# A change to a kernel

A Trainium2 kernel in raw Bass. Each change is traced through the code before it is run; then its result is given, and at the end why.

## The inputs

From the reference program:

~~~python
kernel_name = 'mk_recurrent_d1_jaxref_r4_8a5df0'
~~~

The reference program's inputs, by name, type and shape:

~~~text
L0_attn_hidden_states: float32 [8, 512, 512]
L0_attn_Wqkv_w: float32 [4096, 512]
L0_attn_Wqkv_b: float32 [4096]
L0_attn_lambda_q1: float32 [128]
L0_attn_lambda_k1: float32 [128]
L0_attn_lambda_q2: float32 [128]
L0_attn_lambda_k2: float32 [128]
L0_attn_subln_w: float32 [256]
L0_attn_out_w: float32 [512, 2048]
L0_attn_out_b: float32 [512]
L0_ffn_weight: float32 [512, 512]
L0_ffn_bias: float32 [512]
~~~

## The kernel

This version passes the check below. Parts that the changes do not touch are left out, as marked.

~~~python
import math
from collections import namedtuple
from contextlib import ExitStack
import concourse.bass as bass
from concourse import mybir
F32 = mybir.dt.float32
F16 = mybir.dt.float16
BF16 = mybir.dt.bfloat16
I32 = mybir.dt.int32
ALU = mybir.AluOpType
ACT = mybir.ActivationFunctionType
AX = mybir.AxisListType
MAX_REDUCE = bass.bass_isa.ReduceOp.max
P = 128
B, S, HID = 8, 512, 512
NT = S // P
NC = HID // P
G = 4
CH = 4096
D = 128
E = 2 * D
QC, KC, VC = 0, 16, 24
OC = 16
STEPS = 8
NS = G * STEPS
LAYER = 1
LAMBDA_INIT = 0.8 - 0.6 * math.exp(-0.3 * LAYER)
EPS = 1e-5
HID_ROOT = math.sqrt(HID) * 1.001
EXP_MASK = 0x7F800000
X_SCALE = 16.0
ON_SCALE = 2.0 ** 11
SQ_SCALE = 2.0 ** -4 / ON_SCALE
MASKED = -2.0 ** 126
BIG = 2.0 ** 127
AHEAD = 3
PH = 4 - AHEAD
ROUND = (22 << 23) + (1 << 22)
QUANT = 6
QLINKS = 5
QUANT_AT = {(s + ds, slot): [(k + a, op) for a, op in ops] for s, k in ((1, 0), (3, 2)) for ds, slot, ops in (
    (0, "maxima", [(0, 0), (0, 1), (0, 2), (0, 3)]),
    (0, "projected", [(0, 4), (0, 5), (1, 0), (1, 1), (1, 2), (1, 3)]),
    (1, "projected", [(1, 4), (1, 5)]))}
NORM_AT = {7: range(NT)}
X_STEP = 5
FFN_STEP = 20
W_STEP = STEPS
PROJ_AT = (0, 0, 1, 2, 3, 4, 6, 7)
PROJ = [("k", 0), ("k", 1), ("q", 0), ("q", 1), ("q", 2), ("q", 3), ("v", 0), ("v", 1)]
LAST_PIECES = [[(0, 1), (1, 2), (2, 3), (3, 4), (4, 6), (6, 9), (9, 12), (12, 16)], [(0, 16)]]
LAST_STEP = 3 * STEPS - 2
def schedule(has_prev, has_next):
    steps = [[] for _ in range(NS)]
    for g in (1, 2, 3):
        at = PROJ_AT if g < 3 else (0, 0, 1, 1, 2, 3, 3, 4)
        for s, (kind, j) in zip(at, PROJ):
            steps[(g - 1) * STEPS + s].append((kind, g, j))
    for k in range(NT):
        if has_prev:
            steps[2 * k + 1].append(("out", 0, k))
        first = FFN_STEP + k if has_next else LAST_STEP + 2 * k
        steps[first + 1].append(("ffn", 0, k))
    if has_next:
        last = 3 * STEPS
        for s, (kind, j) in zip(PROJ_AT, PROJ):
            steps[last + s].append((kind, 0, j))
    else:
        pieces = [(k, p) for k in range(NT - 2) for p in range(len(LAST_PIECES[k]))]
        for s, (k, p) in enumerate(pieces):
            steps[LAST_STEP + s].insert(0, ("last", p, k))
    return steps
PROLOGUE = [(kind, 0, j) for kind, j in PROJ]
X_SPLIT = {16: 0, 18: 1, 21: 2, 22: 3}
X_TURN = {21: (0, 1), 22: (2,), 23: (3,)}
Fill = namedtuple("Fill", "kind g j n hi v ffn gate out bank prev")
def plan():
    n = hi = v = ffn = 0
    used, held, bank = [-1, -1], None, 1
    rows = []
    for b in range(-1, B):
        steps = schedule(b > 0, b < B - 1) if b >= 0 else [PROLOGUE]
        for step in steps:
            row = []
            for kind, g, j in step:
                gate = 4 * b + j
                out = 4 * b + (j if kind == "last" else j - NT)
                bank = held if kind == "last" and g else 1 - (bank if held is None else held)
                row.append(Fill(kind, g, j, n, hi, v, ffn, gate, out, bank, used[bank]))
                if kind == "last":
                    held = bank if LAST_PIECES[j][g][1] < OC else None
                used[bank] = n
                n += 1
                hi += kind in ("q", "k")
                v += kind == "v"
                ffn += kind == "ffn"
            rows.append(row)
    end = []
    for k in (NT - 2, NT - 1):
        bank = 1 - bank
        end.append(Fill("out", 0, k, n, 0, 0, 0, 0, (B - 1) * NT + k, bank, used[bank]))
        used[bank] = n
        n += 1
    return rows[0], rows[1:], end
FIRST, PLAN, END = plan()
LAST_FFN = [-1] + [f.n for row in PLAN for f in row if f.kind == "ffn"]
assert len(FIRST) % 2 == 0
NSTEPS = B * NS
def place(n):
    return n // NS, n % NS // STEPS, n % STEPS, (n % STEPS // 2 + 1) * P
def fill_of(kind, b, g, j):
    rows = [FIRST, *PLAN]
    lo = max(0, b * NS + 1 - (NS // 4 if g == 0 and kind in ("q", "k", "v") else 0))
    for row in rows[lo:lo + NS + NS // 4]:
        for f in row:
            if (f.kind, f.g, f.j) == (kind, g, j):
                return f.n
    raise KeyError((kind, b, g, j))
WB = 2 * NC * G
OB = OC * HID // 512
SETUP_BANKS = 4
def setup_order():
    order = [("w", n) for n in range(8)]
    i = 0
    for n in range(8, WB):
        order.append(("w", n))
        if n % 3 == 2 and n >= 14:
            order.append(("fill", i))
            i += 1
    return order + [("fill", m) for m in range(i, len(PROLOGUE))] + [("scores", 0)] + [("o", n) for n in range(OB)] \
        + [("ahead", 0)]
def build(nc, x_d, wqkv_d, bqkv_d, lq1_d, lk1_d, lq2_d, lk2_d, sub_d, ow_d, ob_d, fw_d, fb_d, out_d):
# ... lines 133 to 135 left out
    with ctx:
        def sb(name, shape, dt):
            return ctx.enter_context(nc.sbuf_tensor(name, shape, dt))
        def sem(name):
            return ctx.enter_context(nc.semaphore(name))
        wqkv = sb("wqkv", [P, 2, NC, CH], F16)
        wout = sb("wout", [P, 2, OC, HID], F16)
        wffn = sb("wffn", [P, NC, HID], BF16)
        xT = sb("xT", [P, 2, NC, S], F16)
        heads = sb("heads", [P, 8192], F32)
        qkv = sb("qkv", [P, 8192], F32)
        oT = heads[:].bitcast(F16).rearrange("p (c s t) -> p c s t", s=2, c=OC)
        qkv16 = qkv[:].bitcast(F16).rearrange("p (u n) -> p u n", u=2)
        qT = [qkv16[:, u, 0:4096].rearrange("p (s c t) -> p s c t", s=2, c=4) for u in range(2)]
        kT = [qkv16[:, u, 4096:6144].rearrange("p (s c t) -> p s c t", s=2, c=2) for u in range(2)]
        vv = [qkv16[:, u, 6144:8192].rearrange("p (s k e) -> p s k e", s=2, k=NT) for u in range(2)]
        xin = sb("xin", [P, NT, HID], F32)
        aq = sb("aq", [P, NT, HID], BF16)
        aqT = sb("aqT", [P, NC, P], BF16)
        gate = sb("gate", [P, NT, HID], F32)
        pp = sb("pp", [P, S], F32)
        ph = sb("ph", [P, PH, 2 * S], F16)
        pT = sb("pT", [P, AHEAD, 2 * NT, P], F16)
        on = sb("on", [P, 2, 2, 2, P], F16)
        junk = sb("junk", [P, E], BF16)
        v32 = sb("v32", [P, 2, E], F32)
        res = sb("res", [P, HID], F32)
        xres = sb("xres", [P, HID], F32)
        ident = sb("ident", [P, P], F32)
        mask = sb("mask", [P, S], BF16)
        vbias = sb("vbias", [P, G, E], F32)
        obias = sb("obias", [P, HID], F32)
        fbias = sb("fbias", [P, HID], F32)
        bnat = v32[0:34, 0, 0:P]
        lam4, lam2 = pp, v32[:, 1, :]
        t2 = v32[:].rearrange("p a e -> p (a e)")
        xh = [t[:].bitcast(F16).rearrange("p (s h) -> p s h", s=2) for t in (res, xres)]
        spare = pT[:, 1, :, :].rearrange("p c t -> p (c t)").bitcast(F32)
        bT = spare[:, 0:34]
        babs, bgrp, bound = [spare[:, 64 + 32 * t:96 + 32 * t].rearrange("p (g c) -> p g c", g=G) for t in range(3)]
        amax = sb("amax", [P, G, 8], F32)
        scl = sb("scl", [P, G, 8], F32)
        bsc = sb("bsc", [P, G, 8], F32)
        ssc = sb("ssc", [P, 16], F32)
        small = sb("small", [P, 64], F32)
        neglam, sigma, cout = small[:, 0:1], small[:, 1:2], small[:, 2:3]
        eg = small[:, 4:8]
        subs = small[:, 8:10]
        minushalf = small[:, 10:11]
        eps = small[:, 11:12]
# ... lines 186 to 204 left out
        ps = ctx.enter_context(nc.psum_tensor("ps", [P, 8, 512], F32))
# ... lines 206 to 216 left out
        res_free = sem("res_free")
# ... lines 218 to 245 left out
        oT_done = [sem(f"oT_done{h}") for h in range(2)]
        fill_done = sem("fill_done")
        fill_hi = sem("fill_hi")
        fill_free = sem("fill_free")
# ... lines 250 to 252 left out
        tanh_one = sem("tanh_one")
        gate_done = sem("gate_done")
        gated = sem("gated")
        summed = sem("summed")
        stat1 = sem("stat1")
        stat2 = sem("stat2")
        veps = sem("veps")
        rstd_done = sem("rstd_done")
        centred = sem("centred")
        xn_done = sem("xn_done")
        xh_hi = sem("xh_hi")
        xh_lo = sem("xh_lo")
        xT_done = [sem(f"xT_done{u}") for u in range(2)]
        aT_done = sem("aT_done")
        wT_done = sem("wT_done")
        q_link = sem("q_link")
        step_done = sem("step_done")
        q_added = sem("q_added")
        round_done = sem("round_done")
        q_done = sem("q_done")
        block = ctx.enter_context(nc.Block())
        def wait(eng, s, value):
            if isinstance(value, int) and value <= 0:
                return
            eng.wait_ge(s, value)
        def slot(kind, n):
            t = n if kind == "w" else n + 4
            base = qkv if t < 8 else heads
            return base[:, (t % 8) * 1024:(t % 8 + 1) * 1024].rearrange("p (a n) -> p a n", a=2)
        def setup_bank(m):
            return ps[:, 4 + m % SETUP_BANKS, :]
        def tile_chunk(n):
            g, kind = n // 4, n % 4
            return [KC + 2 * g, QC + 4 * g, QC + 4 * g + 2, VC + 2 * g][kind]
        def chunk_of(kind, g, j):
            return {"q": QC + 4 * g, "k": KC + 2 * g, "v": VC + 2 * g}[kind] + j
        def scol(kind, g, j):
            return {"k": 0, "q": 2, "v": 6}[kind] + (j if kind != "v" else 0)
        def dst(kind, g, j, part):
            return (qT if kind == "q" else kT)[g % 2][:, part, j, :]
        @block.sync
        def _(sp):
            sp.dma_start(bnat[0:32, :], bqkv_d.rearrange("(c p) -> c p", p=P)).then_inc(ld_small, 16)
            sp.dma_start(bnat[32:34, :], sub_d.rearrange("(c p) -> c p", p=P)).then_inc(ld_small, 16)
            def load_w(n):
                c = tile_chunk(n)
                sp.dma_start(slot("w", n), wqkv_d[c * P:(c + 2) * P, :].rearrange("(a p) h -> p a h", p=P))\
                  .then_inc(ld_w[n], 16)
            sp.dma_start(xin[:], x_v[0]).then_inc(ld_x, 16)
            for n, v in enumerate((lq1_d, lk1_d, lq2_d, lk2_d)):
                sp.dma_start(lam4[:, n * D:(n + 1) * D], v.partition_broadcast(P)).then_inc(ld_lam, 16)
            for n in range(4):
                load_w(n)
            sp.dma_start(vbias[:].rearrange("p g e -> p (g e)"),
                         bqkv_d[VC * P:CH].partition_broadcast(P)).then_inc(ld_bias, 16)
            sp.dma_start(obias[:], ob_d.partition_broadcast(P)).then_inc(ld_bias, 16)
            sp.dma_start(fbias[:], fb_d.partition_broadcast(P)).then_inc(ld_bias, 16)
            def transpose_x(n):
                k = n % NT
                sp.wait_ge(xh_lo, n + 1)
                sp.dma_start_transpose(xT[:, :, :, k * P:(k + 1) * P].rearrange("p s a t -> p (s a) t"),
                                       xh[n % 2].rearrange("p s h -> p (s h)")).then_inc(xT_done[n % 2], 16)
            for k in range(NT):
                transpose_x(k)
            for n in range(4, 16):
                load_w(n)
            sp.dma_start(gate[:], fw_d.rearrange("(k p) h -> p k h", p=P)).then_inc(ld_fw, 16)
            for n in range(8):
                sp.wait_ge(su_sq, n // 4 + 2)
                sp.wait_ge(su_pe, 2 * (n + 5))
                nb, half = n // 2, n % 2
                sp.dma_start(slot("o", n), ow_d[nb * P:(nb + 1) * P, half * 1024:(half + 1) * 1024]
                             .rearrange("p (a n) -> p a n", a=2)).then_inc(ld_ow[n], 16)
            def transpose_p(n):
                w = place(n)[3]
                wait(sp, ph_lo, n + 1)
                wait(sp, pv_done, n - AHEAD + 1)
                sp.dma_start_transpose(pT[:, n % AHEAD, 0:2 * w // P, :], ph[:, n % PH, 0:2 * w])\
                  .then_inc(pT_done[n % AHEAD], 16)
            def transpose_o(n):
                b, g, r, _ = place(n)
                i, h = r // 2, r % 2
                wait(sp, on_lo, n + 1)
                if b and g == 0:
                    sp.wait_ge(fill_done, fill_of("out", b, 0, i) + 1)
                c = 4 * g + 2 * h
                sp.dma_start_transpose(oT[:, c:c + 2, :, i * P:(i + 1) * P].rearrange("p c s t -> p (c s) t"),
                                       on[:, h].rearrange("p c s t -> p (c s t)")).then_inc(oT_done[h], 16)
            def residual(b, k):
                sp.dma_start(xres[:], x_v[b, :, k, :]).then_inc(ld_res, 16)
            def store(b, k):
                sp.wait_ge(summed, b * NT + k + 1)
                sp.dma_start(out_v[b, :, k, :], res[:]).then_inc(res_free, 16)
            for n in range(AHEAD - 1):
                transpose_p(n)
            for n in range(NSTEPS):
                b, s = n // NS, n % NS
                if n + AHEAD - 1 < NSTEPS:
                    transpose_p(n + AHEAD - 1)
                if n == NSTEPS - 1:
                    store(b, 0)
                    residual(b, 1)
                if n:
                    transpose_o(n - 1)
                if s == X_STEP and b + 1 < B:
                    sp.wait_ge(q_done, b * NT + 2 * NT if b else NT)
                    sp.dma_start(xin[:], x_v[b + 1]).then_inc(ld_x, 16)
                if b == 0 and W_STEP < s <= W_STEP + NT:
                    k = s - W_STEP - 1
                    sp.wait_ge(q_done, NT + k + 1)
                    sp.dma_start_transpose(wffn[:, :, k * P:(k + 1) * P], gate[:, k, :].bitcast(BF16)[:, 0:HID])\
                      .then_inc(wT_done, 16)
                for k in X_TURN.get(s, ()) if b + 1 < B else ():
                    if k == 0:
                        sp.wait_ge(fill_done, fill_of("v", b, G - 1, 1) + 1)
                    transpose_x((b + 1) * NT + k)
                for f in PLAN[n + 1] if n + 1 < NSTEPS else ():
                    if f.kind == "ffn":
                        sp.wait_ge(q_done, b * NT + (NT if b else 0) + f.j + 1)
                        wait(sp, fill_done, LAST_FFN[f.gate] + 1)
                        sp.dma_start_transpose(aqT[:], aq[:, f.j, :]).then_inc(aT_done, 16)
                if s == 0 and b:
                    for u in range(2):
                        sp.wait_ge(xT_done[u], 16 * (b + 1) * NT // 2)
                    residual(b - 1, 0)
                if b and s in (3, 5, 7, 9):
                    store(b - 1, (s - 3) // 2)
                    if s < 9:
                        residual(b - 1, (s - 1) // 2)
                if b == B - 1 and s == LAST_STEP:
                    residual(b, 0)
            transpose_o(NSTEPS - 1)
            for k in range(1, NT):
                if k > 1:
                    residual(B - 1, k)
                store(B - 1, k)
            sp.wait_ge(res_free, 16 + 16 * B * NT)
        @block.tensor
        def _(pe):
            mm, tr = nc.tensor.matmul, nc.tensor.transpose
            def split3(out, pairs, start=True, stop=True):
                n = len(pairs)
                for j, ((ah, al), (bh, bl)) in enumerate(pairs):
                    mm(out, ah, bh, start=start and j == 0, stop=False)
                    mm(out, ah, bl, start=False, stop=False)
                    last = mm(out, al, bh, start=False, stop=stop and j == n - 1)
                return last
            def fill(f):
                kind, g, j = f.kind, f.g, f.j
                wait(pe, fill_free, f.prev + 1)
                bank = fbank[f.bank]
                if kind in ("q", "k"):
                    c = chunk_of(kind, g, j)
                    ch = slice(c * P, (c + 1) * P)
                    last = split3(bank, [((wqkv[:, 0, a, ch], wqkv[:, 1, a, ch]), (xT[:, 0, a, :], xT[:, 1, a, :]))
                                         for a in range(NC)])
                elif kind == "v":
                    c = chunk_of(kind, g, 0)
                    ch = slice(c * P, (c + 2) * P)
                    for half in range(2):
                        tok = slice((2 * j + half) * P, (2 * j + half + 1) * P)
                        last = split3(bank[:, half * E:(half + 1) * E],
                                      [((xT[:, 0, a, tok], xT[:, 1, a, tok]), (wqkv[:, 0, a, ch], wqkv[:, 1, a, ch]))
                                       for a in range(NC)])
                elif kind == "ffn":
                    for a in range(NC):
                        last = mm(bank, aqT[:, a, :], wffn[:, a, :], start=a == 0, stop=a == NC - 1)
                else:
                    tok = slice(j * P, (j + 1) * P)
                    pairs = [((oT[:, c, 0, tok], oT[:, c, 1, tok]), (wout[:, 0, c, :], wout[:, 1, c, :]))
                             for c in range(OC)]
                    first, end = LAST_PIECES[j][g] if kind == "last" else (0, OC)
                    heads_in = f.out // NT * (G * NT) + j + 1
                    if first < OC - 4:
                        for h in range(2):
                            pe.wait_ge(oT_done[h], 16 * (heads_in + (G - 2) * NT))
                        last = split3(bank, pairs[first:min(end, OC - 4)], start=first == 0, stop=False)
                    if end == OC:
                        for h in range(2):
                            pe.wait_ge(oT_done[h], 16 * (heads_in + (G - 1) * NT))
                        last = split3(bank, pairs[OC - 4:], start=False)
                last.then_inc(fill_done, 1)
            def scores(n):
                b, g, r, w = place(n)
                i, h = r // 2, r % 2
                if r < 2 and n >= 2:
                    pe.wait_ge(fill_free, fill_of("q", b, g, 2 * h + 1) + 1)
                wait(pe, ph_lo, n - 1)
                for m in range(2):
                    q, k = qT[g % 2], kT[g % 2]
                    tok = slice(i * P, w)
                    out = sc_ps[n % 2][:, m, 0:w]
                    qh, ql = q[:, 0, 2 * h + m, tok], q[:, 1, 2 * h + m, tok]
                    mm(out, qh, k[:, 0, m, 0:w], start=True, stop=False)
                    mm(out, qh, k[:, 1, m, 0:w], start=False, stop=False)
                    last = mm(out, ql, k[:, 0, m, 0:w], start=False, stop=True)
                last.then_inc(scores_done, 1)
            def attend(n):
                b, g, r, w = place(n)
                i, u, t = r // 2, n % 2, n % AHEAD
                if r in (0, 4):
                    pe.wait_ge(v_lo, 8 * b + 2 * g + (1 if r == 0 else 2))
                pe.wait_ge(pT_done[t], 16 * (n // AHEAD + 1))
                wait(pe, on_lo, n - 1)
                v = vv[g % 2]
                split3(o_ps[u], [((pT[:, t, k, :], pT[:, t, i + 1 + k, :]), (v[:, 0, k, :], v[:, 1, k, :]))
                                 for k in range(i + 1)]).then_inc(pv_done, 1)
            pe.wait_ge(consts, 10)
            pe.wait_ge(ld_small, 32)
            tr(ps[:, 7, 0:34], bnat, ident[0:34, 0:34]).then_inc(su_bT, 1)
            pe.wait_ge(su_link, 1)
            for kind, n in setup_order():
                if kind == "fill":
                    if n == 0:
                        for u in range(2):
                            pe.wait_ge(xT_done[u], 16 * NT // 2)
                        pe.wait_ge(su_free, 8)
                    fill(FIRST[n])
                    continue
                if kind == "scores":
                    pe.wait_ge(fill_free, len(PROLOGUE) - 4)
                    scores(0)
                    continue
                if kind == "ahead":
                    pe.wait_ge(su_free, WB + OB)
                    pe.wait_ge(fill_free, len(PROLOGUE) - 2)
                    for a in range(1, AHEAD):
                        scores(a)
                    continue
                m = n + (WB if kind == "o" else 0)
                pe.wait_ge((ld_w if kind == "w" else ld_ow)[n // 2], 16)
                wait(pe, su_free, m - (SETUP_BANKS - 1))
                for c in range(4):
                    last = tr(setup_bank(m)[:, c * P:(c + 1) * P], slot(kind, n // 2)[:, n % 2, c * P:(c + 1) * P], ident[:])
                last.then_inc(su_pe, 1)
            for n in range(NSTEPS):
                b, s = n // NS, n % NS
                if n + AHEAD < NSTEPS:
                    scores(n + AHEAD)
                for f in PLAN[n]:
                    if f.kind == "k" and f.g == 0 and f.j == 0:
                        for u in range(2):
                            pe.wait_ge(xT_done[u], 16 * (b + 2) * NT // 2)
                    elif f.kind == "ffn":
                        pe.wait_ge(wT_done, 16 * NT)
                        pe.wait_ge(aT_done, 16 * (f.gate + 1))
                    fill(f)
                attend(n)
            for f in END:
                fill(f)
        @block.scalar
        def _(act):
            run = nc.scalar.activation
            act.wait_ge(su_req, 1)
            run(lamv[:, 2:4], lamv[:, 0:2], ACT.Exp).then_inc(su_exp, 1)
            def square(n):
                t, a = n // 2, n % 2
                act.wait_ge(ld_w[t], 16)
                c, col = tile_chunk(t) + a, 2 * (t % 4) + a
                ins = run(wqkv[:, 0, :, c * P:(c + 1) * P], slot("w", t)[:, a, :].rearrange("p (a n) -> p a n", a=NC),
                          ACT.Square, accum_out=amax[:, t // 4, col:col + 1])
                if n % 8 == 7:
                    ins.then_inc(su_sq, 1)
            def w_high(n):
                t, a = n // 2, n % 2
                act.wait_ge(su_scale, t // 4 + 1)
                act.wait_ge(su_pe, n + 1)
                c, col = tile_chunk(t) + a, 2 * (t % 4) + a
                run(wqkv[:, 0, :, c * P:(c + 1) * P], setup_bank(n).rearrange("p (a n) -> p a n", a=NC),
                    ACT.Copy, scale=scl[:, t // 4, col:col + 1]).then_inc(su_hi, 1)
            def o_square(t):
                act.wait_ge(ld_ow[t], 16)
                nb, c0 = t // 2, t % 2 * 8
                ins = run(wout[:, 0, c0:c0 + 8, nb * P:(nb + 1) * P],
                          slot("o", t).rearrange("p a (c n) -> p (a c) n", n=P), ACT.Square,
                          accum_out=oamax[:, t:t + 1])
                if t == 7:
                    ins.then_inc(su_sq, 1)
            def o_high(n):
                act.wait_ge(su_scale, G + 1)
                act.wait_ge(su_pe, WB + n + 1)
                nb, c0 = n // 4, n % 4 * 4
                v = setup_bank(WB + n).rearrange("p (c e n) -> p e c n", c=2, e=2)
                w = wout[:, 0, c0:c0 + 4, nb * P:(nb + 1) * P].rearrange("p (c e) n -> p e c n", e=2)
                for e in range(2):
                    last = run(w[:, e], v[:, e], ACT.Copy, scale=subs[:, e:e + 1])
                last.then_inc(su_hi, 1)
            def fill(f):
                kind, g, j, n = f.kind, f.g, f.j, f.n
                bank = fbank[f.bank]
                if kind in ("q", "k"):
                    act.wait_ge(fill_done, n + 1)
                    run(dst(kind, g, j, 0), bank, ACT.Identity, bias=bsc[:, g, scol(kind, g, j):scol(kind, g, j) + 1])\
                        .then_inc(fill_hi, 1)
                elif kind == "v":
                    act.wait_ge(fill_free, n + 1)
                    run(vv[g % 2][:, 0, 2 * j:2 * j + 2, :], v32[:], ACT.Copy).then_inc(v_hi, 1)
                elif kind == "ffn":
                    act.wait_ge(fill_free, n + 1)
                    wait(act, gate_done, f.gate)
                    wait(act, v_lo, f.v)
                    run(t2, gate[:, j, :], ACT.Tanh, scale=0.5).then_inc(tanh_done, 1)
            def exps(n):
                u, w = n % 2, place(n)[3]
                wait(act, eps_done, n - 5)
                for a, m in enumerate((1, 0)):
                    act.wait_ge(max_done, 2 * n + a + 1)
                    sc = sc_ps[u][:, m, 0:w]
                    if m == 0:
                        wait(act, comb_done, n)
                    run(sc if m else pp[:, 0:w], sc, ACT.Exp, bias=ebias[:, u, m:m + 1], scale=-1.0,
                        accum_out=psum_l[:, n % 6, m:m + 1]).then_inc(exp_done, 1)
            def p_hi(n):
                u, w = n % 2, place(n)[3]
                act.wait_ge(comb_done, n + 1)
                if n >= PH:
                    act.wait_ge(pT_done[(n - PH) % AHEAD], 16 * ((n - PH) // AHEAD + 1))
                run(ph[:, n % PH, 0:w], sc_ps[u][:, 1, 0:w], ACT.Copy, scale=sigma).then_inc(ph_hi, 1)
            def square_o(n):
                act.wait_ge(pv_done, n + 1)
                run(junk[:], o_ps[n % 2], ACT.Square, scale=SQ_SCALE, accum_out=sumsq[:, n % 2:n % 2 + 1])\
                    .then_inc(sq_done, 1)
            def normalised(n):
                h = n % 2
                act.wait_ge(norm_done, n + 1)
                wait(act, oT_done[h], 16 * (n // 2))
                run(on[:, h, :, 0, :], o_ps[h].rearrange("p (c t) -> p c t", c=2), ACT.Copy,
                    scale=norm[:, n % 6, 1:2]).then_inc(on_hi, 1)
            def x_hi(n):
                act.wait_ge(xn_done, n + 1)
                if n >= 2:
                    act.wait_ge(xT_done[n % 2], 16 * (n // 2))
                if n % NT == 0 and n:
                    act.wait_ge(res_free, 16 + 16 * (n - NT))
                    act.wait_ge(q_done, 2 * NT)
                run(xh[n % 2][:, 0, :], xin[:, n % NT, :], ACT.Copy, scale=X_SCALE).then_inc(xh_hi, 1)
            for n in range(4):
                square(n)
            for k in range(NT):
                x_hi(k)
            for n in range(4, 8):
                square(n)
            for kind, n in setup_order():
                if kind == "fill":
                    fill(FIRST[n])
                elif kind == "w":
                    if n >= WB - 8:
                        o_square(n - (WB - 8))
# ... lines 601 to 612 left out
            def layer_norm(k, n):
                act.wait_ge(centred, n + 1)
                run(xin[:, k, :], xin[:, k, :], ACT.Identity, scale=rstd[:, n % NT, 1:2], bias=rstd[:, n % NT, 2:3])\
                    .then_inc(xn_done, 1)
            for n in range(NSTEPS):
                b, s = n // NS, n % NS
                late = n and any(f.kind == "out" for f in PLAN[n - 1])
                if n and not late:
                    square_o(n - 1)
                if n + AHEAD - 1 < NSTEPS:
                    p_hi(n + AHEAD - 1)
                if late:
# ... lines 625 to 638 left out
        def _(dve):
            ts, tt, stt = nc.vector.tensor_scalar, nc.vector.tensor_tensor, nc.vector.scalar_tensor_tensor
            links = [0]
            def link(ins):
                links[0] += 1
                ins.then_inc(su_link, 1)
                dve.wait_ge(su_link, links[0])
            def power_scale(out, value, power, done=None):
                link(ts(value, value, 2.0 ** -30, None, ALU.max))
                link(ts(value.bitcast(I32), value.bitcast(I32), EXP_MASK, None, ALU.bitwise_and))
                last = ts(out.bitcast(I32), value.bitcast(I32), -1.0, float((254 + power) << 23), ALU.mult, ALU.add)
                if done is not None:
                    last.then_inc(done, 1)
                    last = nc.vector.memset(apart, 0.0)
                link(last)
            def quantise(op, src, q1, q2, out, n):
                def blk(v):
                    return v.rearrange("p (a n) -> p a n", n=32)
                def wide(v):
                    return v.unsqueeze(2).broadcast_to([P, 16, 32])
                bits, base = am[:].bitcast(I32), n * QLINKS
                if op == 0:
                    wait(dve, round_done, n)
                    ts(q1.bitcast(I32), src.bitcast(I32), EXP_MASK, None, ALU.bitwise_and).then_inc(q_link, 1)
                elif op == 1:
                    nc.vector.tensor_reduce(out=am[:, 0, :], in_=blk(src), axis=AX.X, op=ALU.max,
                                            apply_absolute_value=True).then_inc(q_link, 1)
                elif op == 2:
                    wait(dve, q_link, base + 2)
                    ts(bits[:, 1, :], bits[:, 0, :], EXP_MASK, None, ALU.bitwise_and).then_inc(q_link, 1)
                    wait(dve, q_link, base + 3)
                    ts(bits[:, 2, :], bits[:, 1, :], float(ROUND - (2 << 23)), None, ALU.add).then_inc(q_link, 1)
                elif op == 3:
                    wait(dve, q_link, base + 4)
# ... lines 673 to 678 left out
                else:
                    wait(dve, q_link, base + 5)
                    stt(out=blk(out), in0=wide(am[:, 1, :]), scalar=-1.5, in1=blk(q2), op0=ALU.mult,
                        op1=ALU.max).then_inc(q_done, 1)
            dve.wait_ge(su_bT, 1)
            link(nc.vector.tensor_copy(bT, ps[:, 7, 0:34]))
# ... lines 685 to 706 left out
            def w_low(n):
                t, a = n // 2, n % 2
                dve.wait_ge(su_hi, n + 1)
                c, col = tile_chunk(t) + a, 2 * (t % 4) + a
                stt(out=wqkv[:, 1, :, c * P:(c + 1) * P], in0=setup_bank(n).rearrange("p (a n) -> p a n", a=NC),
                    scalar=scl[:, t // 4, col:col + 1], in1=wqkv[:, 0, :, c * P:(c + 1) * P],
                    op0=ALU.mult, op1=ALU.subtract).then_inc(su_free, 1)
            def o_bound():
                dve.wait_ge(su_sq, G + 1)
                nc.vector.tensor_reduce(out=otmp[:, 1:2], in_=bT[:, 32:34], axis=AX.X, op=ALU.max,
                                        apply_absolute_value=True)
                nc.vector.tensor_reduce(out=otmp[:, 0:1], in_=oamax[:, 0:8], axis=AX.X, op=ALU.max).then_inc(su_req, 1)
            def o_scales():
                dve.wait_ge(su_red, G + 1)
                link(tt(otmp[:, 4:5], otmp[:, 2:3], otmp[:, 3:4], ALU.mult))
                power_scale(otmp[:, 5:6], otmp[:, 4:5], 14)
                ts(subs, bT[:, 32:34], otmp[:, 5:6], 1.0 - LAMBDA_INIT, ALU.mult, ALU.mult).then_inc(su_scale, 1)
                link(nc.vector.reciprocal(otmp[:, 6:7], otmp[:, 5:6]))
                ts(obias[:], obias[:], 0.5, None, ALU.mult)
                link(ts(cout, otmp[:, 6:7], 0.5 / ON_SCALE, None, ALU.mult))
            def o_low(n):
                dve.wait_ge(su_hi, WB + n + 1)
                nb, c0 = n // 4, n % 4 * 4
                v = setup_bank(WB + n).rearrange("p (c e n) -> p e c n", c=2, e=2)
                w = [wout[:, part, c0:c0 + 4, nb * P:(nb + 1) * P].rearrange("p (c e) n -> p e c n", e=2)
                     for part in range(2)]
                for e in range(2):
                    last = stt(out=w[1][:, e], in0=v[:, e], scalar=subs[:, e:e + 1], in1=w[0][:, e],
                               op0=ALU.mult, op1=ALU.subtract)
                last.then_inc(su_free, 1)
# ... lines 737 to 743 left out
            def lambdas():
                dve.wait_ge(su_exp, 1)
                link(tt(lamv[:, 4:5], lamv[:, 2:3], lamv[:, 3:4], ALU.subtract))
                link(ts(lamv[:, 5:6], lamv[:, 4:5], LAMBDA_INIT, None, ALU.add))
                link(ts(neglam, lamv[:, 5:6], -1.0, None, ALU.mult))
                link(tt(lamv[:, 6:7], lamv[:, 5:6], neglam, ALU.max))
                link(ts(lamv[:, 7:8], lamv[:, 6:7], float(S), 1.0, ALU.mult, ALU.add))
                power_scale(sigma, lamv[:, 7:8], 14)
            def layer_norm(k, n, loaded):
                wait(dve, xn_done, n - NT + 1)
                if k == 0:
                    wait(dve, ld_x, loaded)
                nc.vector.bn_stats(stats[:, n % NT, :], xin[:, k, :]).then_inc(stat1, 1)
                wait(dve, stat1, n + 1)
                nc.vector.memset(apart, 0.0)
                nc.vector.bn_aggr(mv[:, n % NT, :], stats[:, n % NT, :]).then_inc(stat2, 1)
            def quantise_x(b, k, op):
                if (k, op) == (0, 0):
                    wait(dve, v_lo, STEPS * b + 2)
                    wait(dve, gate_done, b * NT)
                quantise(op, xin[:, k, :], t2 if b else res[:], xin[:, k, :], aq[:, k, :], b * NT + k + (NT if b else 0))
            def quantise_w(k, op):
                if (k, op) == (0, 0):
                    dve.wait_ge(ld_fw, 16)
                quantise(op, gate[:, k, :], res[:], xres[:], gate[:, k, :].bitcast(BF16)[:, 0:HID], NT + k)
            def fill(f):
                kind, g, j, n = f.kind, f.g, f.j, f.n
                bank = fbank[f.bank]
                if kind in ("q", "k"):
                    dve.wait_ge(fill_hi, f.hi + 1)
                    c = scol(kind, g, j)
                    stt(out=dst(kind, g, j, 1), in0=bank, scalar=bsc[:, g, c:c + 1], in1=dst(kind, g, j, 0),
                        op0=ALU.add, op1=ALU.subtract).then_inc(fill_free, 1)
                elif kind == "v":
                    dve.wait_ge(fill_done, n + 1)
                    wait(dve, v_lo, f.v)
                    wait(dve, gate_done, f.ffn)
                    tt(v32[:], bank.rearrange("p (a e) -> p a e", a=2),
                       vbias[:, g, :].unsqueeze(1).broadcast_to([P, 2, E]), ALU.add).then_inc(fill_free, 1)
                elif kind == "ffn":
                    dve.wait_ge(fill_done, n + 1)
                    wait(dve, gated, f.gate - NT + 1)
                    tt(gate[:, j, :], bank, fbias[:], ALU.add).then_inc(fill_free, 1)
                elif kind == "last" and LAST_PIECES[j][g][1] < OC:
                    dve.wait_ge(fill_done, n + 1)
                    nc.vector.memset(apart, 0.0).then_inc(fill_free, 1)
                else:
                    dve.wait_ge(fill_done, n + 1)
                    dve.wait_ge(res_free, 16 * (f.out + 1))
                    stt(out=res[:], in0=bank, scalar=cout, in1=obias[:], op0=ALU.mult, op1=ALU.add)\
                        .then_inc(fill_free, 1)
            def maxima(n, m):
                b, g, r, w = place(n)
                u = n % 2
                dve.wait_ge(scores_done, n + 1)
                c = 4 * g + 2 * (r % 2) + m
                sc = sc_ps[u][:, m, 0:w]
                nc.vector.tensor_tensor_reduce(sc, sc, mask[:, S - w:S], ssc[:, c:c + 1], BIG, ALU.add, ALU.min,
                                               ebias[:, u, m:m + 1]).then_inc(max_done, 1)
            def combine(n):
                u, w = n % 2, place(n)[3]
                dve.wait_ge(coef_done, n + 1)
                stt(out=sc_ps[u][:, 1, 0:w], in0=sc_ps[u][:, 1, 0:w], scalar=coef[:, u:u + 1], in1=pp[:, 0:w],
                    op0=ALU.mult, op1=ALU.add).then_inc(comb_done, 1)
            def p_lo(n):
                u, w = n % 2, place(n)[3]
                dve.wait_ge(ph_hi, n + 1)
                stt(out=ph[:, n % PH, w:2 * w], in0=sc_ps[u][:, 1, 0:w], scalar=sigma, in1=ph[:, n % PH, 0:w],
                    op0=ALU.mult, op1=ALU.subtract).then_inc(ph_lo, 1)
            def normalised_lo(n):
                h = n % 2
                dve.wait_ge(on_hi, n + 1)
                stt(out=on[:, h, :, 1, :], in0=o_ps[h].rearrange("p (c t) -> p c t", c=2),
                    scalar=norm[:, n % 6, 1:2], in1=on[:, h, :, 0, :], op0=ALU.mult, op1=ALU.subtract)\
                    .then_inc(on_lo, 1)
            for k in range(NT):
                layer_norm(k, k, 16)
                if k == 0:
                    lambdas()
                dve.wait_ge(rstd_done, k + 1)
                ts(xin[:, k, :], xin[:, k, :], mv[:, k, 0:1], rstd[:, k, 1:2], ALU.subtract, ALU.mult)\
                    .then_inc(xn_done, 1)
            def x_lo(n):
                dve.wait_ge(xh_hi, n + 1)
                stt(out=xh[n % 2][:, 1, :], in0=xin[:, n % NT, :], scalar=X_SCALE, in1=xh[n % 2][:, 0, :],
                    op0=ALU.mult, op1=ALU.subtract).then_inc(xh_lo, 1)
            for k in range(NT):
                x_lo(k)
            dve.wait_ge(ld_bias, 48)
            dve.wait_ge(res_free, 16)
            for kind, n in setup_order():
                if kind == "fill":
                    fill(FIRST[n])
                    if n == len(PROLOGUE) - 2:
                        o_bound()
                elif kind == "scores":
                    maxima(0, 1)
# ... lines 841 to 855 left out
            def prepare(b, s, slot):
                for k, op in QUANT_AT.get((s, slot), ()):
                    quantise_x(b, k, op)
                if b == 0 and W_STEP <= s < W_STEP + NT:
                    for op in range(4) if slot == "maxima" else range(4, QUANT):
                        quantise_w(s - W_STEP, op)
                for k in NORM_AT.get(s, ()) if slot == "projected" and b + 1 < B else ():
                    layer_norm(k, (b + 1) * NT + k, (b + 2) * 16)
            for n in range(NSTEPS):
                b, s = n // NS, n % NS
                late = [f for f in PLAN[n - 1] if f.kind == "out"] if n else []
                if n + AHEAD - 1 < NSTEPS:
                    combine(n + AHEAD - 1)
                if n + AHEAD < NSTEPS and not late:
# ... lines 870 to 891 left out
        def _(pool):
# ... lines 893 to 901 left out
            for v, value in ((eps, EPS), (minushalf, -0.5), (half, 0.5), (root_hid, HID_ROOT), (one, 1.0), (minusone, -1.0)):
                nc.gpsimd.memset(v, value).then_inc(consts, 1)
            nc.gpsimd.memset(res[:], 0.0).then_inc(res_free, 16)
            pool.wait_ge(consts, 10)
            def round_off(src, q1, q2, n):
                wait(pool, step_done, n + 1)
                pt(q2, src, q1, ALU.add).then_inc(q_added, 1)
                wait(pool, q_added, n + 1)
                pt(q2, q2, q1, ALU.subtract).then_inc(round_done, 1)
            def root(n):
                m, r = mv[:, n % NT, :], rstd[:, n % NT, :]
                wait(pool, stat2, n + 1)
                pt(r[:, 0:1], m[:, 1:2], eps, ALU.add).then_inc(veps, 1)
                wait(pool, veps, n + 1)
                pt(r[:, 1:2], r[:, 0:1], minushalf, ALU.pow).then_inc(rstd_done, 1)
                wait(pool, rstd_done, n + 1)
                nc.gpsimd.tensor_scalar(r[:, 2:3], m[:, 0:1], r[:, 1:2], minusone, ALU.mult, ALU.mult).then_inc(centred, 1)
            links = [0]
            def link(ins):
                links[0] += 1
                ins.then_inc(su_pool, 1)
                pool.wait_ge(su_pool, links[0])
            def bounds(g):
                b = bound[:, g, :]
                pool.wait_ge(su_sq, g + 1)
                pool.wait_ge(su_req, 1)
                link(pt(b, amax[:, g, :], half.broadcast_to([P, 8]), ALU.pow))
                link(pt(b, b, root_hid.broadcast_to([P, 8]), ALU.mult))
                link(pt(b, b, babs[:, g, :], ALU.add))
                nc.gpsimd.partition_all_reduce(amax[:, g, :], b, P, MAX_REDUCE).then_inc(su_red, 1)
# ... lines 932 to 936 left out
            def round_x(b, k):
                round_off(xin[:, k, :], t2 if b else res[:], xin[:, k, :], b * NT + k + (NT if b else 0))
            def v_low(g, j, nv):
                pool.wait_ge(v_hi, nv + 1)
                pt(vv[g % 2][:, 1, 2 * j:2 * j + 2, :], v32[:], vv[g % 2][:, 0, 2 * j:2 * j + 2, :],
                   ALU.subtract).then_inc(v_lo, 1)
# ... lines 943 to 947 left out
            def gating(f):
                pool.wait_ge(tanh_done, f.gate + 1)
                pt(t2, t2, one.broadcast_to([P, HID]), ALU.add).then_inc(tanh_one, 1)
                pool.wait_ge(tanh_one, f.gate + 1)
                pt(gate[:, f.j, :], t2, gate[:, f.j, :], ALU.mult).then_inc(gate_done, 1)
            def finish(f):
                pool.wait_ge(fill_free, f.n + 1)
                pt(res[:], res[:], gate[:, f.j, :], ALU.mult).then_inc(gated, 1)
                pool.wait_ge(gated, f.out + 1)
                pool.wait_ge(ld_res, (f.out + 1) * 16)
                pt(res[:], res[:], xres[:], ALU.add).then_inc(summed, 1)
            def eps_of(n):
                g = place(n)[1]
                l1, l2, nr = psum_l[:, n % 6, 0:1], psum_l[:, n % 6, 1:2], norm[:, n % 6, :]
                pool.wait_ge(exp_done, 2 * n + 2)
                pt(recip[:], l2, minusone, ALU.pow).then_inc(recip_done, 1)
                pool.wait_ge(recip_done, n + 1)
                nc.gpsimd.tensor_scalar(coef[:, n % 2:n % 2 + 1], recip[:], l1, neglam, ALU.mult, ALU.mult)\
                  .then_inc(coef_done, 1)
                wait(pool, on_lo, n - 5)
                nc.gpsimd.tensor_scalar(nr[:, 0:1], l1, l1, eg[:, g:g + 1], ALU.mult, ALU.mult).then_inc(eps_done, 1)
            def norm_of(n):
                nr = norm[:, n % 6, :]
                pool.wait_ge(sq_done, n + 1)
                pool.wait_ge(eps_done, n + 1)
                pt(var[:], nr[:, 0:1], sumsq[:, n % 2:n % 2 + 1], ALU.add).then_inc(var_done, 1)
                pool.wait_ge(var_done, n + 1)
                pt(nr[:, 1:2], var[:], minushalf, ALU.pow).then_inc(norm_done, 1)
# ... lines 976 to 1003 left out
_INS = ["L0_attn_hidden_states", "L0_attn_Wqkv_w", "L0_attn_Wqkv_b", "L0_attn_lambda_q1", "L0_attn_lambda_k1",
        "L0_attn_lambda_q2", "L0_attn_lambda_k2", "L0_attn_subln_w", "L0_attn_out_w", "L0_attn_out_b",
        "L0_ffn_weight", "L0_ffn_bias"]
def kernel(**inputs):
# ... lines 1008 to 1013 left out
    for name in _INS:
        a = _np.ascontiguousarray(inputs[name])
        arrays[f"in_{name}"] = a
        args.append(nc.dram_tensor(f"in_{name}", a.shape, _mybir.dt.from_np(a.dtype), kind="ExternalInput").ap())
    args.append(nc.dram_tensor("out_x", (B, S, HID), F32, kind="ExternalOutput").ap())
# ... lines 1019 to 1022 left out
~~~

## The check

Each version is built for the chip and then run in the instruction-level simulator with its race detector on. The run must end, and the outputs must be finite and agree with the reference within bounds. A version can fail by a data race, a semaphore race, a deadlock, NaN or inf, wrong values, a read of memory that it has not written, or a refusal by the build. The simulator fills memory that was never written with NaN and refuses most reads of bytes that still belong to an earlier tile.

## Change 1, to the kernel above

~~~diff
--- before.py
+++ after.py
@@ -38,14 +38,14 @@
 ROUND = (22 << 23) + (1 << 22)
 QUANT = 6
 QLINKS = 5
+W_STEP = 5
+X_STEP = 5
+FFN_STEP = 10
 QUANT_AT = {(s + ds, slot): [(k + a, op) for a, op in ops] for s, k in ((1, 0), (3, 2)) for ds, slot, ops in (
     (0, "maxima", [(0, 0), (0, 1), (0, 2), (0, 3)]),
     (0, "projected", [(0, 4), (0, 5), (1, 0), (1, 1), (1, 2), (1, 3)]),
     (1, "projected", [(1, 4), (1, 5)]))}
 NORM_AT = {7: range(NT)}
-X_STEP = 5
-FFN_STEP = 20
-W_STEP = STEPS
 PROJ_AT = (0, 0, 1, 2, 3, 4, 6, 7)
 PROJ = [("k", 0), ("k", 1), ("q", 0), ("q", 1), ("q", 2), ("q", 3), ("v", 0), ("v", 1)]
 LAST_PIECES = [[(0, 1), (1, 2), (2, 3), (3, 4), (4, 6), (6, 9), (9, 12), (12, 16)], [(0, 16)]]
@@ -59,8 +59,7 @@
     for k in range(NT):
         if has_prev:
             steps[2 * k + 1].append(("out", 0, k))
-        first = FFN_STEP + k if has_next else LAST_STEP + 2 * k
-        steps[first + 1].append(("ffn", 0, k))
+        steps[FFN_STEP + k].append(("ffn", 0, k))
     if has_next:
         last = 3 * STEPS
         for s, (kind, j) in zip(PROJ_AT, PROJ):
@@ -103,7 +102,6 @@
         n += 1
     return rows[0], rows[1:], end
 FIRST, PLAN, END = plan()
-LAST_FFN = [-1] + [f.n for row in PLAN for f in row if f.kind == "ffn"]
 assert len(FIRST) % 2 == 0
 NSTEPS = B * NS
 def place(n):
@@ -151,7 +149,6 @@
         vv = [qkv16[:, u, 6144:8192].rearrange("p (s k e) -> p s k e", s=2, k=NT) for u in range(2)]
         xin = sb("xin", [P, NT, HID], F32)
         aq = sb("aq", [P, NT, HID], BF16)
-        aqT = sb("aqT", [P, NC, P], BF16)
         gate = sb("gate", [P, NT, HID], F32)
         pp = sb("pp", [P, S], F32)
         ph = sb("ph", [P, PH, 2 * S], F16)
@@ -169,6 +166,8 @@
         bnat = v32[0:34, 0, 0:P]
         lam4, lam2 = pp, v32[:, 1, :]
         t2 = v32[:].rearrange("p a e -> p (a e)")
+        aqT = [t[:].bitcast(BF16)[:, u * HID:(u + 1) * HID].rearrange("p (a t) -> p a t", a=NC)
+               for t in (xres, res) for u in range(2)]
         xh = [t[:].bitcast(F16).rearrange("p (s h) -> p s h", s=2) for t in (res, xres)]
         spare = pT[:, 1, :, :].rearrange("p c t -> p (c t)").bitcast(F32)
         bT = spare[:, 0:34]
@@ -263,7 +262,7 @@
         xh_hi = sem("xh_hi")
         xh_lo = sem("xh_lo")
         xT_done = [sem(f"xT_done{u}") for u in range(2)]
-        aT_done = sem("aT_done")
+        aT_done = [sem(f"aT_done{u}") for u in range(2)]
         wT_done = sem("wT_done")
         q_link = sem("q_link")
         step_done = sem("step_done")
@@ -352,8 +351,6 @@
                 if n == NSTEPS - 1:
                     store(b, 0)
                     residual(b, 1)
-                if n:
-                    transpose_o(n - 1)
                 if s == X_STEP and b + 1 < B:
                     sp.wait_ge(q_done, b * NT + 2 * NT if b else NT)
                     sp.dma_start(xin[:], x_v[b + 1]).then_inc(ld_x, 16)
@@ -366,11 +363,6 @@
                     if k == 0:
                         sp.wait_ge(fill_done, fill_of("v", b, G - 1, 1) + 1)
                     transpose_x((b + 1) * NT + k)
-                for f in PLAN[n + 1] if n + 1 < NSTEPS else ():
-                    if f.kind == "ffn":
-                        sp.wait_ge(q_done, b * NT + (NT if b else 0) + f.j + 1)
-                        wait(sp, fill_done, LAST_FFN[f.gate] + 1)
-                        sp.dma_start_transpose(aqT[:], aq[:, f.j, :]).then_inc(aT_done, 16)
                 if s == 0 and b:
                     for u in range(2):
                         sp.wait_ge(xT_done[u], 16 * (b + 1) * NT // 2)
@@ -381,6 +373,18 @@
                         residual(b - 1, (s - 1) // 2)
                 if b == B - 1 and s == LAST_STEP:
                     residual(b, 0)
+                for k in {FFN_STEP - 1: (0, 1), FFN_STEP: (2, 3)}.get(s, ()):
+                    if k == 0:
+                        sp.wait_ge(q_done, (b + 1) * NT + (NT if b else 0))
+                    if k == 2:
+                        sp.wait_ge(res_free, 16 + 16 * b * NT)
+                    sp.dma_start_transpose(aqT[k], aq[:, k, :]).then_inc(aT_done[k % 2], 16)
+                if b and s < STEPS and s % 2:
+                    continue
+                if b and 0 < s <= STEPS:
+                    transpose_o(n - 2)
+                if n:
+                    transpose_o(n - 1)
             transpose_o(NSTEPS - 1)
             for k in range(1, NT):
                 if k > 1:
@@ -416,7 +420,7 @@
                                        for a in range(NC)])
                 elif kind == "ffn":
                     for a in range(NC):
-                        last = mm(bank, aqT[:, a, :], wffn[:, a, :], start=a == 0, stop=a == NC - 1)
+                        last = mm(bank, aqT[j][:, a, :], wffn[:, a, :], start=a == 0, stop=a == NC - 1)
                 else:
                     tok = slice(j * P, (j + 1) * P)
                     pairs = [((oT[:, c, 0, tok], oT[:, c, 1, tok]), (wout[:, 0, c, :], wout[:, 1, c, :]))
@@ -495,7 +499,7 @@
                             pe.wait_ge(xT_done[u], 16 * (b + 2) * NT // 2)
                     elif f.kind == "ffn":
                         pe.wait_ge(wT_done, 16 * NT)
-                        pe.wait_ge(aT_done, 16 * (f.gate + 1))
+                        pe.wait_ge(aT_done[f.j % 2], 16 * (f.gate // 2 + 1))
                     fill(f)
                 attend(n)
             for f in END:
~~~

### Trace

1. Hunks in order.
- Constants: `W_STEP` 8→5, `FFN_STEP` 20→10, `X_STEP` unchanged.
- `schedule`: ffn fills go to rows 10..13 in every batch, the last one included.
- `LAST_FFN` and the `aqT` buffer go.
- `aqT` becomes four bf16 views: 0 and 1 in `xres`, 2 and 3 in `res`.
- `aT_done` becomes two semaphores.
- Sync: `transpose_o` moves to the loop's end and is paired for odd/even steps below 8 when b>0. The per-ffn `aqT` transpose with its `fill_done` wait goes. A block at s=9 issues k=0,1 and at s=10 issues k=2,3.
- PE: reads `aqT[j]` and waits `aT_done[f.j % 2]`.

2. Shapes. `xres` is [P,512] F32, so its bf16 view has 1024 columns. Each half is 512 columns, rearranged to [P,4,128], the shape of the old `aqT`. `res` and `xres` are created above the new lines. SBUF shrinks by 1 KiB per partition. The transpose has a 2-byte dtype, an SBUF destination and 1024-byte offsets within the tile. This closes.

3. W quantisation. `QUANT_AT` uses steps 1 to 4, with tile 3 ending at `(4, "projected")`. The weight tiles use steps 5..8, so they do not overlap. Sync transposes weight k at s=6+k, waiting `q_done >= 5+k`; the last is at s=9 with `q_done >= 8`. PE waits `wT_done >= 64` at step 10, and all four are issued by then. The pool side of this scheduling is partly left out.

4. Are `xres` and `res` free when `aqT` is written, b=0? The block's own `q_done` wait is only `q_done >= 4`, while quantise_w still uses `res` and `xres` until `q_done` 8. However, in the same trip s=9 the W block comes earlier on the Sync queue and waits `NT + k + 1` = 8. The DVE operation behind that count reads q2 and follows the pool's rounding. Sync cannot issue k=0 before it, so this closes.

5. b>0. At s=9 `store(b-1,3)` waits `summed >= 4b`. The pool's `summed` operation is the last reader of `xres`, so k=0,1 are safe. For `res`, k=2 waits `res_free >= 16+64b`, that is, the completion of every store so far. quantise_x uses `t2` and `xin` when b>0. This closes.

6. Later writers of those bytes. `x_hi` writes `res` at s=16 and `xres` at s=18. ACT's ffn fill waits `fill_free >= n+1`, which DVE raises after `fill_done` of that ffn. Rows 10..13 come before 16, so PE's reads have ended. `residual(b,0)` at s=22 of the last batch follows `pv_done` waits far past step 13. DVE's write of `res` in "last" rows follows its own ffn fills. `aq` is rewritten at the next batch's step 1 behind `gate_done >= 4b`. These close.

7. `t2` and `gate`. v fills sit at rows 6, 7, 14 and 15, with the ffn fills between them. ACT waits `v_lo, f.v`; the v fill at row 14 waits `gate_done, f.ffn`. DVE's gate write waits `gated >= f.gate-3`, satisfied by finishes of rows 1, 3, 5 and 7. For b=0 `gate` still holds weights, but the ffn matmul already waited for `wT_done` 64. This closes.

8. Does the paired `transpose_o` deadlock? For b>0: s=1 skips, s=2 issues o(0),o(1); s=4 issues o(2),o(3); s=8 issues o(6),o(7); s=9 issues o(8). None is lost or doubled. `normalised(2)` waits `oT_done[0]` for o(0), issued at s=2. Sync at s=2 needs `ph_lo >= 5` and `pv_done >= 2`, neither of which needs normalised(2). `normalised(4)` needs o(2), issued at s=4 behind `ph_lo >= 7` and `pv_done >= 4`; attend(3) needs only `on_lo >= 2`. The out fill awaited by o(6) is in row 7. The stores at s=3,5,7,9 wait on rows 1,3,5,7, as before. No cycle appears in the printed lines.

9. `aT_done` counts. Batch b, j=0: gate=4b, so PE waits `aT_done[0] >= 16*(2b+1)`; j=2 waits `16*(2b+2)`. For b=0 these are 16 and 32. Can k=2's increments satisfy j=0's wait? Both k=0 and k=2 increment `aT_done[0]`. What must happen between issuing k=0 (s=9) and issuing k=2 (s=10)?
- `transpose_o(8)`: `on_lo >= 9`.
- `transpose_p(12)`: `ph_lo >= 13`, `pv_done >= 10`, which is attend(9).
- k=2: `res_free >= 16+64b`.
Sync never waits on `aT_done`.

10. Does any of those imply k=0 landed? PE meets `aT_done[0]` in loop 10, after attend(9), so `pv_done >= 10` does not. `on_lo >= 9` concerns step 8. `res_free` comes from stores and the first memset. `ph_lo >= 13` comes from p_lo(12): it needs scores(12), issued in PE loop 9, combine(12), first in DVE loop 10, and p_hi(12), printed near the head of ACT loop 10. Only a DVE order with fill(ffn 0) ahead of p_lo(12) would help; the rest of that loop is left out. p_lo's printed inputs do not need that fill.

11. Does issuing on one queue order them? The Trainium skill's DMA page says completion is not FIFO per issuing engine, and that two DMAs in flight on one semaphore can let a wait pass before the earlier one has fully landed. The old block waited `fill_done, LAST_FFN[f.gate] + 1` before each transpose, keeping one in flight; that wait is gone. The other reused semaphores keep one in flight: `transpose_p(n)` waits `pv_done` of n-3, and `x_hi` waits `xT_done[n%2]`. The pair k=1, k=3 on `aT_done[1]` has the same form. For k=3, j=1's wait is in PE loop 11.

12. Weighing. The buffer reuse closes through `q_done`, `summed` and `res_free`, and the schedule does not lock. What remains is `aT_done[0]`: j=0's wait for 16 can be met by the increments of k=0 or k=2, with no printed line ordering k=2's issue behind k=0's completion. Only an unseen DVE order could supply it. The forecast is a semaphore race, with a pass as the alternative if DVE's ffn fill precedes p_lo.

Verdict before the run: it fails with a semaphore race (chance of passing: 41 in 100).

### Result

The version failed with a semaphore race.

~~~text
SemaphoreRace: SP (I-179) increments semaphore 183:aT_done0 from 16 to 32 and is not ordered after PE (I-2477)'s wait for it >= 16, which can be met by SP (I-171) (incremented it to 16) and also by this update: on hardware the wait may pass after either.
~~~

## Trying a fix

Steps 9 to 12 found this. With b=0, SP (I-171) is tile k=0's transpose and SP (I-179) k=2's; PE (I-2477) waits for j=0's 16 on aT_done0. Each semaphore must instead carry one trip's pair, with its whole count awaited.

~~~diff
--- before.py
+++ after.py
@@ -379,5 +379,5 @@
                     if k == 2:
                         sp.wait_ge(res_free, 16 + 16 * b * NT)
-                    sp.dma_start_transpose(aqT[k], aq[:, k, :]).then_inc(aT_done[k % 2], 16)
+                    sp.dma_start_transpose(aqT[k], aq[:, k, :]).then_inc(aT_done[k // 2], 16)
                 if b and s < STEPS and s % 2:
                     continue
@@ -500,5 +500,5 @@
                     elif f.kind == "ffn":
                         pe.wait_ge(wT_done, 16 * NT)
-                        pe.wait_ge(aT_done[f.j % 2], 16 * (f.gate // 2 + 1))
+                        pe.wait_ge(aT_done[f.j // 2], 32 * (f.gate // NT + 1))
                     fill(f)
                 attend(n)
~~~

Tiles 0 and 1 now bring aT_done[0] to 32*(b+1), and tiles 2 and 3 do so for aT_done[1], so each wait needs both transposes of its pair. The next batch's increments follow later pv_done waits, hence PE's waits. Row 10 also awaits k=1, issued in the same trip with no wait between, so no cycle is added. No semaphore is added. The remaining risk is a fault hidden in left-out lines, such as the pool's order. Chance of passing: 80 in 100.

The patched version passed the check.

The pass confirms that pairing tiles by trip removes the race; the patched version was not run on a chip. It cures the fault: each wait counts every increment its semaphore has at that point, and the next pair's come behind a later `pv_done` wait. It adds some order: the first product no longer starts before tile 1 has landed, nor the third before tile 3. The four transposes are still issued without a wait on an earlier ffn fill. The try's "must" is too strong: a semaphore for each of the four tiles would also keep every wait exact.

## Why change 1 failed

The deciding rule is in the message and the Trainium skill's DMA page: with two DMAs in flight on one semaphore, early engine completions of the later can fill the count. Before the change, `wait(sp, fill_done, LAST_FFN[f.gate] + 1)` held each transpose behind the previous ffn fill. Without it, k=2's increments are ordered neither after PE's wait nor after the increments of k=0 that it counts. A chip could then read a partly landed `aqT[0]`; this was not run on a chip.

The trace in hindsight. The forecast was right, by the real cause. Steps 9 to 11 decided it. Step 10 left open an unseen DVE order; the result settles that none protects the pair.

Step 11 is false where it says "The other reused semaphores keep one in flight": `wT_done` takes four transposes, none of which waits for the one before to land, and is safe because PE waits for the full total, 64. The patched version uses the same idea for each pair. Step 8 is false in "attend(3) needs only `on_lo >= 2`": it also waits `pT_done[0]` at 32 in batch 0's numbering, whose transpose is issued earlier, so its finding stands. Step 7's list of v rows is incomplete: there are also v fills at rows 19 and 20 and, in every batch but the last, at rows 30 and 31. They come after the ffn rows and wait in the same way, so its finding stands too.

To carry over. When a change issues several DMAs ahead on one semaphore, check each wait that counts only some of them: every increment that it does not count must be ordered behind that wait, or behind the completion of the increments that it counts. Otherwise the wait must count every DMA in flight on that semaphore, or each tile needs its own semaphore.
